# A change to a kernel

A Trainium2 kernel in raw Bass. Each change is traced through the code before it is run; then its result is given, and at the end why.

## The inputs

From the reference program:

~~~python
kernel_name = 'mk_seq_postln_d2_jaxref_r8_2a2c57'
~~~

The reference program's inputs, by name, type and shape:

~~~text
L0_attn_hidden_size: float32 [4, 256, 512]
L0_attn_Wq_c: float32 [192, 512]
L0_attn_bq_c: float32 [192]
L0_attn_Wq_up: float32 [6144, 192]
L0_attn_bq_up: float32 [6144]
L0_attn_Wkv_c: float32 [128, 512]
L0_attn_bkv_c: float32 [128]
L0_attn_Wkv_up: float32 [8192, 64]
L0_attn_bkv_up: float32 [8192]
L0_attn_Wo: float32 [512, 128]
L0_attn_bo: float32 [512]
L0_ffn_gate_wq: int32 [1376, 512]
L0_ffn_up_wq: int32 [1376, 512]
L0_ffn_down_wq: int32 [512, 1376]
L0_ffn_gate_scale: float32 [1376]
L0_ffn_up_scale: float32 [1376]
L0_ffn_down_scale: float32 [512]
L1_attn_wq: float32 [512, 6144]
L1_attn_wkv: float32 [512, 8256]
L1_attn_wo: float32 [4096, 512]
L1_ffn_W: float32 [512, 512]
L1_ffn_b: float32 [512]
L1_ffn_Wq: float32 [256, 512]
L1_ffn_Wk: float32 [256, 512]
L1_ffn_A: float32 [8, 16, 512]
L1_ffn_Bm: float32 [8, 512, 16]
~~~

## The kernel

This version passes the check below. Parts that the changes do not touch are left out, as marked.

~~~python
from contextlib import ExitStack
import numpy as np
import concourse.bass as bass
from concourse import mybir
F32 = mybir.dt.float32
F32R = mybir.dt.float32r
I32 = mybir.dt.int32
ALU = mybir.AluOpType
ACT = mybir.ActivationFunctionType
AX = mybir.AxisListType.X
P = 128
NB, S, HID = 4, 256, 512
T = NB * S
NT = T // P
# ... lines 15 to 17 left out
NH = 32
# ... lines 19 to 25 left out
NG = NH // 2
E, DK, R = 8, 32, 16
W1F = HID + 2 * E * DK + E * R
def f32(ap):
    return ap.bitcast(F32)
def need(eng, sem, value):
    if isinstance(value, int) and value <= 0:
        return
    eng.wait_ge(sem, value)
def loop(eng, n, body):
    body(0)
    with eng.Fori(1, n) as i:
        body(i)
def plain(eng, sem):
    eng.sem_inc(sem, 1)
# ... lines 41 to 47 left out
    def sb(self, name, shape, dt=F32):
        return self.ctx.enter_context(self.nc.sbuf_tensor(f"{self.tag}_{name}", shape, dt))
# ... lines 50 to 53 left out
def build(nc, io):
    with ExitStack() as ctx:
# ... lines 56 to 59 left out
        g["ident"] = k.sb("ident", [P, P])
# ... lines 61 to 90 left out
def attention0_prepare(nc, k, io, g):
    res, ident = g["res"], g["ident"]
# ... lines 93 to 96 left out
    cs = k.sb("cs", [P, NT, P], F32R)
    acc0 = k.ps("acc0")
    acc1 = k.ps("acc1")
    with ExitStack() as ctx:
# ... lines 101 to 106 left out
        bias = t.sb("bias", [P, 3])
        zero = t.sb("zero", [P, P])
        banks = [t.ps(f"b{i}") for i in range(4)]
        s_x, s_w = k.sem("x_in"), k.sem("w_in")
        s_xk = [k.sem(f"xk{i}") for i in range(KC)]
        s_res = k.sem("res_in")
        s_id, s_whi, s_wlo = k.sem("ident"), k.sem("whi"), k.sem("wlo")
# ... lines 114 to 117 left out
        with nc.Block() as block:
            @block.sync
            def _(sp):
                sp.dma_start(wraw[:, :, :], io["w_down0"].rearrange("(c p) n -> p c n", p=P)).then_inc(s_w, 16)
                for c in range(KC):
                    sp.dma_start(xraw[:, c, :], io["xT"][c * P:(c + 1) * P, :]).then_inc(s_xk[c], 16)
                sp.dma_start(bias[:, :], io["b_down0"]).then_inc(s_x, 16)
                sp.dma_start(res[:, :, :], io["x"].rearrange("(t p) n -> p t n", p=P)).then_inc(s_res, 16)
                sp.wait_ge(s_res, 16)
            @block.gpsimd
            def _(pool):
                pool.memset(ident[:, :], 0.0).then_inc(s_id, 1)
                pool.memset(zero[:, :], 0.0).then_inc(s_id, 1)
                pool.wait_ge(s_id, 2)
                pool.affine_select(out=ident[:, :], in_=ident[:, :], compare_op=ALU.not_equal, fill=1.0, base=0,
                                   pattern=[[-1, P]], channel_multiplier=1).then_inc(s_id, 1)
            @block.scalar
            def _(act):
                act.wait_ge(s_w, 16)
# ... lines 137 to 141 left out
                for i, (m, n) in enumerate(chunks):
                    tok = slice(n * HALF, (n + 1) * HALF)
                    act.wait_ge(s_mm, i + 1)
                    if m == 2:
                        act.activation(kvraw[:, tok], banks[i % 2][:, :], ACT.Identity,
                                       bias=bias[:, m:m + 1]).then_inc(s_raw, 1)
                        act.wait_ge(s_raw, n + 1)
                        act.activation(kv[0][:, tok], kvraw[:, tok], ACT.Identity).then_inc(s_hi, 1)
                    else:
                        out = qa[0] if m == 0 else qb
                        act.activation(out[:, tok], banks[i % 2][:, :], ACT.Identity,
                                       bias=bias[:, m:m + 1]).then_inc(s_hi, 1)
                for n in range(2):
                    act.wait_ge(s_tr, n + 1)
                    src = banks[2 + n][:, :].rearrange("p (t l) -> p t l", l=P)
                    act.activation(cs[:, 4 * n:4 * n + 4, 0:KVL], src[:, :, 0:KVL], ACT.Identity).then_inc(s_chi, 1)
            @block.vector
            def _(dve):
                dve.wait_ge(s_whi, 1)
                dve.tensor_tensor(wlo[:, :, :], wraw[:, :, :], f32(whi[:, :, :]), ALU.subtract).then_inc(s_wlo, 1)
                for c in range(KC):
                    dve.wait_ge(s_xhi, c + 1)
                    dve.tensor_tensor(xlo[:, c, :], xraw[:, c, :], f32(xhi[:, c, :]), ALU.subtract).then_inc(s_xlo, 1)
                dve.wait_ge(s_x, 16)
                for i, (m, n) in enumerate(chunks):
                    tok = slice(n * HALF, (n + 1) * HALF)
                    dve.wait_ge(s_hi, i + 1)
                    if m == 2:
                        dve.tensor_tensor(kv[1][:, tok], kvraw[:, tok], f32(kv[0][:, tok]),
                                          ALU.subtract).then_inc(s_lo, 1)
                    else:
                        r = slice(0, P) if m == 0 else slice(QL - P, P)
                        hi, lo = (qa[0], qa[1]) if m == 0 else (qb, qb)
                        dve.scalar_tensor_tensor(out=lo[r, tok], in0=banks[i % 2][r, :], scalar=bias[r, m:m + 1],
                                                 in1=f32(hi[r, tok]), op0=ALU.add, op1=ALU.subtract).then_inc(s_lo, 1)
                for n in range(2):
                    dve.wait_ge(s_chi, n + 1)
                    src = banks[2 + n][:, :].rearrange("p (t l) -> p t l", l=P)
                    dve.tensor_tensor(cs[:, 4 * n:4 * n + 4, KVL:P], src[:, :, 0:KVL],
                                      f32(cs[:, 4 * n:4 * n + 4, 0:KVL]), ALU.subtract).then_inc(s_clo, 1)
            @block.tensor
            def _(pe):
# ... lines 184 to 195 left out
                for n in range(2):
                    for j in range(4):
                        a = (4 * n + j) * P
                        mm = pe.transpose(banks[2 + n][:, j * P:(j + 1) * P], kvraw[:, a:a + P], ident[:, :])
                    mm.then_inc(s_tr, 1)
                for acc in (acc0, acc1):
                    for j in range(4):
                        pe.matmul(acc[:, j * P:(j + 1) * P], zero[:, :], zero[:, :], start=(j == 0), stop=False,
                                  skip_group_check=True)
    return dict(qa=qa, qb=qb, kv=kv, cs=cs, acc=(acc0, acc1))
# ... lines 206 to 211 stand in the diff
        wk = w[:, 2 * P:2 * P + KVL]
        rope = w[:, 2 * P + KVL:2 * P + KVL + 2 * ROPE].rearrange("p (a n) -> p a n", a=2)
        bcols = w[:, W0 - 2:W0]
        wv = t.sb("wv", [P, VH])
        wvs = (t.sb("wv_hi", [P, VH], F32R), t.sb("wv_lo", [P, VH], F32R))
        gm = t.sb("gm", [P, 2, P])
# ... lines 218 to 229 stand in the diff
        bo = t.ps("bo")
        s_w, s_wv, s_tick = k.sem("w0_in"), k.sem("wv_in"), g["tick"]
        s_gmm, s_graw, s_gpool, s_ghi, s_glo = (k.sem(x) for x in ("g_mm", "g_raw", "g_pool", "g_hi", "g_lo"))
        s_qmm, s_qhi, s_qlo = k.sem("q_mm"), k.sem("q_hi"), k.sem("q_lo")
        s_smm, s_max, s_exp, s_inv, s_norm = (k.sem(x) for x in ("s_mm", "s_max", "s_exp", "s_inv", "s_norm"))
# ... lines 235 to 249 stand in the diff
                      .then_inc(s_w, 16)
# ... lines 251 to 273 stand in the diff
                    act.wait_ge(s_graw, h + 1)
                    act.wait_ge(s_gpool, h + 1)
                    act.activation(gms[0][:, :, :], gm[:, :, :], ACT.Identity).then_inc(s_ghi, 1)
                def query(p, par):
                    act.wait_ge(s_qmm, p + 1)
                    act.activation(q[par][0][:, :], bq[:, :], ACT.Identity, bias=gb[:, :]).then_inc(s_qhi, 1)
# ... lines 280 to 316 stand in the diff
                    dve.wait_ge(s_gmm, h + 1)
                    dve.tensor_scalar(gm[:, :, 0:KVL], bq[:, 0:2 * KVL].rearrange("p (a n) -> p a n", a=2), SCALE0,
                                      None, ALU.mult)
                    dve.wait_ge(s_gpool, h + 1)
                    dve.tensor_scalar(gb[0:KVL, :], bq[0:KVL, 2 * KVL:2 * KVL + 1], SCALE0, None,
                                      ALU.mult).then_inc(s_graw, 1)
                def merged_lo(h):
                    dve.wait_ge(s_ghi, h + 1)
                    dve.tensor_tensor(gms[1][:, :, :], gm[:, :, :], f32(gms[0][:, :, :]), ALU.subtract)\
                       .then_inc(s_glo, 1)
                def query(p, par):
                    dve.wait_ge(s_qhi, p + 1)
                    dve.scalar_tensor_tensor(out=q[par][1][:, :], in0=bq[:, :], scalar=gb[:, 0:1],
                                             in1=f32(q[par][0][:, :]), op0=ALU.add, op1=ALU.subtract)\
# ... lines 331 to 379 stand in the diff
                    pe.wait_ge(s_w, 16 * h + 16)
                    need(pe, s_qlo, 2 * h)
                    for a in range(2):
                        pe.matmul(bq[:, a * KVL:(a + 1) * KVL], w[:, a * P:(a + 1) * P], wk, start=(a == 0),
                                  stop=True, skip_group_check=True)
                    pe.matmul(bq[0:KVL, 2 * KVL:2 * KVL + 1], wk, bcols[:, 0:1], start=False, stop=True,
                              skip_group_check=True).then_inc(s_gmm, 1)
                def query(h, p, c):
                    pe.wait_ge(s_glo, h + 1)
                    need(pe, s_qlo, p)
                    tok = slice(c * HALF, (c + 1) * HALF)
                    matmul3(pe, bq[:, :], (gms[0][:, 0, :], gms[1][:, 0, :]), (qa[0][:, tok], qa[1][:, tok]), True,
                            False)
                    pe.matmul(bq[:, :], gms[0][:, 1, :], qb[:, tok], start=False, stop=False, skip_group_check=True)
                    pe.matmul(bq[:, :], gms[1][:, 1, :], qb[:, tok], start=False, stop=True, skip_group_check=True)\
                      .then_inc(s_qmm, 1)
                def scores(s, p, b):
                    pe.wait_ge(s_qlo, p + 1)
                    need(pe, s_exp, s - 1)
                    par = b // 2
                    keys = slice(b * S, (b + 1) * S)
                    for i in range(2):
                        a = (b % 2) * S + i * P
                        m = matmul3(pe, bs[b % 2][:, i * S:(i + 1) * S],
                                    (q[par][0][:, a:a + P], q[par][1][:, a:a + P]),
                                    (kv[0][:, keys], kv[1][:, keys]), i == 0, i == 1)
                    m.then_inc(s_smm, 1)
                def turn(s, b):
                    pe.wait_ge(s_norm, s + 1)
                    need(pe, s_tlo, s - 1)
# ... lines 410 to 416 stand in the diff
                    if b % 2 == 0:
                        need(pe, s_olo, p)
# ... lines 419 to 425 stand in the diff
                def project(h, p, c):
                    pe.wait_ge(s_olo, p + 1)
# ... lines 428 to 459 stand in the diff
        t = Kit(nc, ctx, "o")
        wo = t.sb("wo", [P, HID])
        bv = t.sb("bv", [P, NH])
        bvs = t.sb("bvs", [P, 1])
        bo = t.sb("bo", [P, HID])
        os = t.sb("os", [P, T])
        banks = [t.ps(f"b{i}") for i in range(2)]
        s_in, s_b, s_os, s_pre, s_mm, s_add = (k.sem(x) for x in ("oo_in", "oo_b", "oo_os", "oo_pre", "oo_mm", "oo_add"))
        with nc.Block() as block:
            @block.sync
            def _(sp):
                sp.dma_start(bv[:, :], io["bv0"]).then_inc(s_in, 16)
                sp.dma_start(wo[:, :], io["wo0"]).then_inc(s_in, 16)
                sp.dma_start(bo[:, :], io["bo0"][None, :].to_broadcast([P, HID])).then_inc(s_in, 16)
# ... lines 474 to 479 left out
            def _(dve):
                dve.wait_ge(s_in, 48)
                dve.tensor_reduce(bvs[:, :], bv[:, :], AX, ALU.add).then_inc(s_b, 1)
# ... lines 483 to 487 left out
            def _(act):
                act.wait_ge(s_b, 1)
                for c in range(2):
                    act.activation(os[:, c * HALF:(c + 1) * HALF], acc[c][:, :], ACT.Identity, bias=bvs[:, :])\
# ... lines 492 to 500 left out
def layernorm(nc, k, g, nth):
    res, ident = g["res"], g["ident"]
# ... lines 503 to 510 left out
    s_c, s_st, s_mv, s_add, s_rs, s_xn, s_cp, s_t, s_hi, s_lo = g["ln"].values()
    base = nth * NT
    with nc.Block() as block:
        @block.gpsimd
        def _(pool):
            pool.memset(mh[:, :], -0.5).then_inc(s_c, 1)
            pool.wait_ge(s_c, nth + 1)
            def round_(i):
                for u in range(2):
                    j = 2 * i + u
                    need(pool, s_add, base + j + 1)
                    pool.tensor_tensor(rs[:, :], mv[:, 1:2], mh[:, :], ALU.pow).then_inc(s_rs, 1)
                    need(pool, s_xn, base + j + 1)
                    plain(pool, s_tick)
                    pool.tensor_copy(res[:, bass.ds(j, 1), :].rearrange("p a n -> p (a n)"), xn[:, u, :])\
                        .then_inc(s_cp, 1)
            loop(pool, NT // 2, round_)
        @block.vector
        def _(dve):
            def round_(i):
                for u in range(2):
# ... lines 532 to 542 left out
                    dve.tensor_scalar(xn[:, u, :], row, mv[:, 0:1], rs[:, 0:1], ALU.subtract, ALU.mult)\
                       .then_inc(s_xn, 1)
                    need(dve, s_hi, base + j + 1)
                    dve.tensor_tensor(xlo[:, :, bass.ds(j * P, P)], banks[u][:, :].rearrange("p (c n) -> p c n", c=KC),
                                      f32(xhi[:, :, bass.ds(j * P, P)]), ALU.subtract).then_inc(s_lo, 1)
            loop(dve, NT // 2, round_)
        @block.scalar
        def _(act):
            def round_(i):
                for u in range(2):
                    j = 2 * i + u
                    need(act, s_t, base + j + 1)
                    act.activation(xhi[:, :, bass.ds(j * P, P)], banks[u][:, :].rearrange("p (c n) -> p c n", c=KC),
                                   ACT.Identity).then_inc(s_hi, 1)
            loop(act, NT // 2, round_)
        @block.tensor
        def _(pe):
            def round_(i):
                for u in range(2):
                    j = 2 * i + u
                    need(pe, s_xn, base + j + 1)
                    need(pe, s_lo, base + 2 * i)
                    for c in range(KC):
                        m = pe.transpose(banks[u][:, c * P:(c + 1) * P], xn[:, u, c * P:(c + 1) * P], ident[:, :])
                    m.then_inc(s_t, 1)
            loop(pe, NT // 2, round_)
def ffn0(nc, k, io, g):
# ... lines 570 to 584 left out
    s_whi = [k.sem(f"w{i}_hi") for i in range(3)]
    s_wlo = [k.sem(f"w{i}_lo") for i in range(3)]
# ... lines 587 to 589 left out
    with nc.Block() as block:
        @block.sync
        def _(sp):
            sp.dma_start(gs[:, :], io["gate_scale"]).then_inc(s_sc, 16)
            sp.dma_start(us[:, :], io["up_scale"]).then_inc(s_sc, 16)
            sp.dma_start(ds[:, :], io["down_scale"][None, :].to_broadcast([P, HID])).then_inc(s_sc, 16)
            for c in range(2):
                def round_(i):
                    n = c * NI + i
                    for j in range(3):
                        need(sp, s_wlo[j], n)
                        sp.dma_start(wi[:, j, :], io["w_ffn0"][bass.ds(i, 1), :, j * HID:(j + 1) * HID]
                                     .rearrange("a p n -> (a p) n")).then_inc(s_in[j], 16)
                loop(sp, NI, round_)
        @block.scalar
        def _(act):
# ... lines 606 to 611 left out
            for c in range(2):
                def round_(i):
                    n = c * NI + i
                    whi(0, n)
                    whi(1, n)
                    need(act, s_mm[0], n + 1)
                    need(act, s_h, n)
                    act.activation(act_g[:, :], bg[:, :], ACT.Silu, scale=gs[:, bass.ds(i, 1)]).then_inc(s_sg, 1)
                    need(act, s_h, n + 1)
                    need(act, s_mm[2], n)
                    act.activation(hs[0][:, :], h[:, :], ACT.Identity).then_inc(s_hhi, 1)
                    whi(2, n)
                loop(act, NI, round_)
        @block.vector
        def _(dve):
            dve.wait_ge(s_sc, 48)
            def wlo(j, n):
                dve.wait_ge(s_whi[j], n + 1)
                dve.tensor_tensor(ws[1][:, j, :], wi[:, j, :], f32(ws[0][:, j, :]), ALU.subtract).then_inc(s_wlo[j], 1)
            for c in range(2):
                def round_(i):
                    n = c * NI + i
                    wlo(0, n)
                    wlo(1, n)
                    need(dve, s_sg, n + 1)
                    need(dve, s_mm[1], n + 1)
                    need(dve, s_hlo, n)
                    dve.scalar_tensor_tensor(out=h[:, :], in0=bu[:, :], scalar=us[:, bass.ds(i, 1)], in1=act_g[:, :],
                                             op0=ALU.mult, op1=ALU.mult).then_inc(s_h, 1)
                    need(dve, s_hhi, n + 1)
                    dve.tensor_tensor(hs[1][:, :], h[:, :], f32(hs[0][:, :]), ALU.subtract).then_inc(s_hlo, 1)
                    wlo(2, n)
                loop(dve, NI, round_)
                dve.wait_ge(s_mm[2], (c + 1) * NI)
                for j in range(4):
                    if c or j >= 2:
                        dve.wait_ge(s_res, 4 * c + j - 1)
                    dve.tensor_tensor(y[:, j % 2, :], bd[j][:, :], ds[:, :], ALU.mult).then_inc(s_y, 1)
# ... lines 650 to 657 left out
        def _(pe):
# ... lines 659 to 664 left out
            def down(n, first):
                pe.wait_ge(s_hlo, n + 1)
                pe.wait_ge(s_wlo[2], n + 1)
                for j in range(4):
                    hh = tuple(x[:, j * P:(j + 1) * P] for x in hs)
                    m = matmul3(pe, bd[j][:, :], hh, (ws[0][:, 2, :], ws[1][:, 2, :]), first, False)
                m.then_inc(s_mm[2], 1)
            for c in range(2):
                tok = slice(c * HALF, (c + 1) * HALF)
                def step(i, first=False, second=False):
# ... lines 675 to 679 left out
                    if not first:
                        down(n - 1, second)
                step(0, first=True)
# ... lines 683 to 685 left out
                with pe.Fori(2, NI) as i:
                    step(i)
                down(c * NI + NI - 1, False)
def attention1(nc, k, io, g):
    res, ident = g["res"], g["ident"]
# ... lines 691 to 697 left out
    ws = {n: (k.sb(f"w{n}_hi", [P, m], F32R), k.sb(f"w{n}_lo", [P, m], F32R)) for n, m in PIECES}
    qk = [(k.sb(f"qk{i}_hi", [P, 4, HALF], F32R), k.sb(f"qk{i}_lo", [P, 4, HALF], F32R)) for i in range(2)]
    v = [(k.sb(f"v{i}_hi", [P, 4, 2 * DV], F32R), k.sb(f"v{i}_lo", [P, 4, 2 * DV], F32R)) for i in range(2)]
    oT = [(k.sb(f"oT{i}_hi", [P, 2, HALF], F32R), k.sb(f"oT{i}_lo", [P, 2, HALF], F32R)) for i in range(2)]
    pr = k.sb("pr", [P, 3 * P])
    pt = (k.sb("pt_hi", [P, 3 * P], F32R), k.sb("pt_lo", [P, 3 * P], F32R))
    mask = k.sb("mask", [P, P])
    nmax, rsum, rinv = k.sb("nmax", [P, 2]), k.sb("rsum", [P, 2]), k.sb("rinv", [P, 2])
    bj = [k.ps(f"bj{i}") for i in range(3)]
    bs = [k.ps(f"bs{i}") for i in range(2)]
    bt = k.ps("bt")
# ... lines 709 to 716 left out
    s_smm, s_mk, s_max, s_exp, s_inv, s_norm = (k.sem(x) for x in ("smm", "mk", "max", "exp", "inv", "norm"))
    s_tmm, s_thi, s_tlo, s_pv, s_ohi, s_olo = (k.sem(x) for x in ("tmm", "thi", "tlo", "pv", "ohi", "olo"))
    QK = ("q0", "k0", "q1", "k1")
    def sweep(eng, prologue, body, epilogue):
        for t in range(4):
            prologue(t)
        body(0, True, False)
        with eng.Fori(1, NG - 1) as gr:
            body(gr, False, False)
        body(NG - 1, False, True)
        epilogue()
    with nc.Block() as block:
        @block.sync
        def _(sp):
            def round_(gr):
                for n in ("q0", "k0", "v", "q1", "k1", "o"):
                    m = dict(PIECES)[n]
                    need(sp, s_wlo[n], gr)
                    sp.dma_start(raw[n][:, :], io["w_attn1"][bass.ds(gr, 1), :, off[n]:off[n] + m]
                                 .rearrange("a p n -> (a p) n")).then_inc(s_in[n], 16)
            loop(sp, NG, round_)
        @block.gpsimd
        def _(pool):
# ... lines 740 to 743 left out
            def split(n, gr, used):
# ... lines 745 to 750 left out
                pool.tensor_tensor(ws[n][1][:, :], raw[n][:, :], f32(ws[n][0][:, :]), ALU.subtract)\
                    .then_inc(s_wlo[n], 1)
            def body(gr, last):
                r = 4 + 8 * gr
                if not last:
                    split("q0", gr + 1, [(s_jmm[0], r + 1)])
                    split("k0", gr + 1, [(s_jmm[0], r + 2)])
                    split("v", gr + 1, [(s_jmm[2], r + 2)])
                    split("q1", gr + 1, [(s_jmm[0], r + 3)])
                    split("k1", gr + 1, [(s_jmm[0], r + 4)])
                split("o", gr, [(s_jmm[2], r + 4)])
            for n in ("q0", "k0", "v", "q1", "k1"):
                split(n, 0, [])
            def round_(gr):
                body(gr, False)
            loop(pool, NG - 1, round_)
            body(NG - 1, True)
# ... lines 768 to 775 left out
        def _(pe):
            def project(kind, bank, r, gr, t, c):
# ... lines 778 to 803 left out
            def step(s, r, gr, c, t, has_next, has_prev, attend=True):
# ... lines 805 to 811 left out
                if attend:
# ... lines 813 to 816 left out
                    q = [tuple(x[:, 2 * hd, b * S + i * P:b * S + (i + 1) * P] for x in qk[par]) for i in range(2)]
                    kk = [tuple(x[:, 2 * hd + 1, b * S:b * S + (i + 1) * P] for x in qk[par]) for i in range(2)]
                    matmul3(pe, bs[t % 2][:, 0:P], q[0], kk[0], True, False)
                    matmul3(pe, bs[t % 2][:, P:3 * P], q[1], kk[1], False, True).then_inc(s_smm, 1)
                for bank in range(3):
                    if bank == 1 and attend:
                        pe.wait_ge(s_norm, s + 1)
                        need(pe, s_tlo, s)
                        for i in range(3):
                            m = pe.transpose(bt[:, i * P:(i + 1) * P], pr[:, i * P:(i + 1) * P], ident[:, :])
                        m.then_inc(s_tmm, 1)
                    if bank in kinds:
                        project(kinds[bank], bank, r, *(prv if kinds[bank] == "o" else nxt)[:1], t,
# ... lines 830 to 832 left out
                if attend:
                    pe.wait_ge(s_tlo, s + 1)
                    need(pe, s_olo, s - 1)
                    out = bo[t % 2]
                    for kt in range(2):
                        vv = tuple(x[:, 2 * b + kt, hd * DV:(hd + 1) * DV] for x in v[par])
                        p = tuple(x[:, 2 * kt * P:(2 + kt) * P] for x in pt)
                        m = matmul3(pe, out[:, kt * P:2 * P], vv, p, kt == 0, kt == 1)
                    m.then_inc(s_pv, 1)
            def body(gr, first, last):
                for c in range(2):
                    for t in range(4):
                        s = 8 * gr + 4 * c + t
                        step(s, s + 4, gr, c, t, not (last and c == 1), not (first and c == 0))
            def epilogue():
                for t in (2, 3):
                    r = 8 * NG + 4 + t - 2
                    for bank in (1, 2):
                        if t == 2:
                            pe.wait_ge(s_olo, 8 * NG)
                        project("o", bank, r, NG - 1, t, 1)
            sweep(pe, lambda t: step(None, t, 0, 0, t, True, False, attend=False), body, epilogue)
        @block.scalar
        def _(act):
# ... lines 857 to 864 left out
            def step(s, r, c, t, has_next, has_prev, attend=True):
                hd = t % 2
                if attend:
                    if not (isinstance(s, int) and s == 0):
                        outs(s - 1, (t - 1) % 4, c if t else 1 - c)
                    act.wait_ge(s_max, s + 1)
                    for i in range(2):
                        m = act.activation(pr[:, i * P:(2 * i + 1) * P], bs[t % 2][:, i * P:(2 * i + 1) * P], ACT.Exp,
                                           bias=nmax[:, i:i + 1], accum_out=rsum[:, i:i + 1])
# ... lines 874 to 879 left out
                if attend:
                    act.wait_ge(s_tmm, s + 1)
                    act.activation(pt[0][:, :], bt[:, 0:3 * P], ACT.Identity).then_inc(s_thi, 1)
# ... lines 883 to 885 left out
            def outs(s, t, c):
                act.wait_ge(s_pv, s + 1)
                b, hd = t // 2, t % 2
                act.activation(oT[c][0][:, hd, b * S:(b + 1) * S], bo[t % 2][:, 0:S], ACT.Identity)\
                   .then_inc(s_ohi, 1)
            def body(gr, first, last):
                for c in range(2):
                    for t in range(4):
                        s = 8 * gr + 4 * c + t
                        step(s, s + 4, c, t, not (last and c == 1), not (first and c == 0))
            sweep(act, lambda t: step(None, t, 0, t, True, False, attend=False), body,
                  lambda: outs(8 * NG - 1, 3, 1))
        @block.vector
        def _(dve):
            hi_count = {0: 0, 1: 0, 2: 0}
            def store(kind, bank, r, gr, t, c):
                if kind == "qk":
                    dve.wait_ge(s_jhi[0], r + 1)
                    if t % 2 == 0:
                        m = dve.scalar_tensor_tensor(out=qk[c][1][:, t, :], in0=bj[0][:, :], scalar=SCALE1,
                                                     in1=f32(qk[c][0][:, t, :]), op0=ALU.mult, op1=ALU.subtract)
                    else:
                        m = dve.tensor_tensor(qk[c][1][:, t, :], bj[0][:, :], f32(qk[c][0][:, t, :]), ALU.subtract)
                elif kind == "v":
                    dve.wait_ge(s_jhi[bank], (r - t) // 2 + t + 1)
                    j = 2 * t + bank - 1
                    m = dve.tensor_tensor(v[c][1][:, j, :], bj[bank][:, 0:2 * DV], f32(v[c][0][:, j, :]),
                                          ALU.subtract)
# ... lines 914 to 918 left out
            def outs(s, t, c):
                dve.wait_ge(s_ohi, s + 1)
                b, hd = t // 2, t % 2
                dve.tensor_tensor(oT[c][1][:, hd, b * S:(b + 1) * S], bo[t % 2][:, 0:S],
                                  f32(oT[c][0][:, hd, b * S:(b + 1) * S]), ALU.subtract).then_inc(s_olo, 1)
            def step(s, r, c, t, has_next, has_prev, attend=True):
                kinds = dict((bank, kind) for kind, bank in proj_kinds(t, has_next, has_prev))
                if attend:
                    if not (isinstance(s, int) and s == 0):
                        outs(s - 1, (t - 1) % 4, c if t else 1 - c)
                    dve.wait_ge(s_smm, s + 1)
                    sc = bs[t % 2][:, :].rearrange("p (a n) -> p a n", n=S)
                    both = mask[:, :][:, None, :].to_broadcast([P, 2, P])
                    dve.tensor_tensor(sc[:, :, 0:P], sc[:, :, 0:P], both, ALU.add).then_inc(s_mk, 1)
                    dve.wait_ge(s_mk, s + 1)
                    dve.tensor_reduce(nmax[:, 0:1], bs[t % 2][:, 0:P], AX, ALU.max, negate=True)
# ... lines 935 to 937 left out
                    dve.reciprocal(rinv[:, :], rsum[:, :]).then_inc(s_inv, 1)
                    dve.wait_ge(s_inv, s + 1)
                    dve.tensor_scalar(pr[:, 0:P], pr[:, 0:P], rinv[:, 0:1], None, ALU.mult)
                    dve.tensor_scalar(pr[:, P:3 * P], pr[:, P:3 * P], rinv[:, 1:2], None, ALU.mult)\
                       .then_inc(s_norm, 1)
                for bank in range(3):
                    if bank == 1 and attend:
                        dve.wait_ge(s_thi, s + 1)
                        dve.tensor_tensor(pt[1][:, :], bt[:, 0:3 * P], f32(pt[0][:, :]), ALU.subtract)\
                           .then_inc(s_tlo, 1)
# ... lines 948 to 953 left out
            def body(gr, first, last):
                for c in range(2):
                    for t in range(4):
                        s = 8 * gr + 4 * c + t
                        step(s, s + 4, c, t, not (last and c == 1), not (first and c == 0))
# ... lines 959 to 965 left out
def ffn1(nc, k, io, g):
    res, ident = g["res"], g["ident"]
# ... lines 968 to 997 left out
    with nc.Block() as block:
        @block.sync
        def _(sp):
            sp.dma_start(wraw[:, :, :], io["w_ffn1"].rearrange("(c p) n -> p c n", p=P)).then_inc(s_in, 16)
            sp.dma_start(braw[:, :], io["bm1"]).then_inc(s_in, 16)
            sp.dma_start(bb[:, :], io["b1"][None, :].to_broadcast([P, HID])).then_inc(s_in, 16)
            def round_(i):
                need(sp, s_yo, i + 1)
                sp.dma_start(out[bass.ds(i, 1), :, :].rearrange("a p n -> (a p) n"), yo[:, :]).then_inc(s_out, 16)
            loop(sp, NT, round_)
            sp.wait_ge(s_out, 16 * NT)
        @block.gpsimd
        def _(pool):
# ... lines 1011 to 1013 left out
            def round_(i):
                need(pool, s_v, 2 * i + 1)
                pool.tensor_tensor(rs[:, :], mv[:, 1:2], mh[:, :], ALU.pow).then_inc(s_rs, 1)
                need(pool, s_x, i + 1)
                pool.tensor_tensor(xb[:, :], x[:, :], bb[:, :], ALU.add).then_inc(s_xb, 1)
                need(pool, s_v, 2 * i + 2)
                pool.tensor_tensor(rs2[:, :], mv2[:, 1:2], mh[:, :], ALU.pow).then_inc(s_rs2, 1)
            loop(pool, NT, round_)
        @block.scalar
        def _(act):
# ... lines 1024 to 1028 left out
            def round_(i):
                need(act, s_tx, i + 1)
                act.activation(xT[0][:, :], bx[:, :], ACT.Identity).then_inc(s_xhi, 1)
                need(act, s_qk, i + 1)
                act.activation(qs[:, :], bqk[:, 0:E * DK], ACT.Identity).then_inc(s_q, 1)
                need(act, s_d, ND * i + 7)
                act.activation(ex[:, :], sc[:, :], ACT.Exp, bias=nms[:, :], scale=inv, accum_out=sm[:, :])\
                   .then_inc(s_ex, 1)
                need(act, s_tw, i + 1)
                act.activation(whT[0][:, :], bw[:, 0:P], ACT.Identity).then_inc(s_whT, 1)
            loop(act, NT, round_)
        @block.vector
        def _(dve):
            for c in range(KC):
                dve.wait_ge(s_whi, c + 1)
                dve.tensor_tensor(ws[1][:, c, :], wraw[:, c, :], f32(ws[0][:, c, :]), ALU.subtract).then_inc(s_wlo, 1)
            dve.wait_ge(s_whi, KC + 1)
            dve.tensor_tensor(bm[1][:, :], braw[:, :], f32(bm[0][:, :]), ALU.subtract).then_inc(s_wlo, 1)
            def round_(i):
# ... lines 1048 to 1059 left out
                dve.tensor_scalar(x[:, :], row, mv[:, 0:1], rs[:, 0:1], ALU.subtract, ALU.mult).then_inc(s_x, 1)
                need(dve, s_xhi, i + 1)
                dve.tensor_tensor(xT[1][:, :], bx[:, :], f32(xT[0][:, :]), ALU.subtract).then_inc(s_xlo, 1)
# ... lines 1063 to 1072 left out
                dve.tensor_tensor(wh[:, :, :], bh[:, 0:P].rearrange("p (e r) -> p e r", e=E),
                                  gate[:, :][:, :, None].to_broadcast([P, E, R]), ALU.mult).then_inc(s_wh, 1)
                need(dve, s_whT, i + 1)
                dve.tensor_tensor(whT[1][:, :], bw[:, 0:P], f32(whT[0][:, :]), ALU.subtract).then_inc(s_whl, 1)
# ... lines 1077 to 1088 left out
        def _(pe):
# ... lines 1090 to 1095 left out
            def round_(i):
# ... lines 1097 to 1105 left out
                pe.transpose(bw[:, 0:P], wh[:, :, :].rearrange("p e r -> p (e r)"), ident[:, :]).then_inc(s_tw, 1)
# ... lines 1107 to 1111 left out
def _lay_out(i):
# ... lines 1113 to 1126 left out
    bias = np.zeros((NH, P, 2), f)
# ... lines 1128 to 1175 left out
~~~

## The check

Each version is built for the chip and then run in the instruction-level simulator with its race detector on. The run must end, and the outputs must be finite and agree with the reference within bounds. A version can fail by a data race, a semaphore race, a deadlock, NaN or inf, wrong values, a read of memory that it has not written, or a refusal by the build. The simulator fills memory that was never written with NaN and refuses most reads of bytes that still belong to an earlier tile.

## Change 1, to the kernel above

~~~diff
--- before.py
+++ after.py
@@ -206,6 +206,7 @@
 def attention0_heads(nc, k, io, g, lat):
     qa, qb, kv, cs, acc = lat["qa"], lat["qb"], lat["kv"], lat["cs"], lat["acc"]
     ident = g["ident"]
+    NS, NPAIR = NB * NH, 2 * NH
     with ExitStack() as ctx:
         t = Kit(nc, ctx, "h")
         w = t.sb("w", [P, W0])
@@ -218,12 +219,12 @@
         gms = (t.sb("gm_hi", [P, 2, P], F32R), t.sb("gm_lo", [P, 2, P], F32R))
         gb = t.sb("gb", [P, 1])
         q = [(t.sb(f"q{i}_hi", [P, HALF], F32R), t.sb(f"q{i}_lo", [P, HALF], F32R)) for i in range(2)]
-        pr = [t.sb(f"pr{i}", [P, 2, S]) for i in range(2)]
-        pt = [(t.sb(f"pt{i}_hi", [P, 2, S], F32R), t.sb(f"pt{i}_lo", [P, 2, S], F32R)) for i in range(2)]
         o = [(t.sb(f"o{i}_hi", [P, HALF], F32R), t.sb(f"o{i}_lo", [P, HALF], F32R)) for i in range(2)]
-        nmax = [t.sb(f"nmax{i}", [P, 2]) for i in range(2)]
-        rsum = [t.sb(f"rsum{i}", [P, 2]) for i in range(2)]
-        rinv = [t.sb(f"rinv{i}", [P, 2]) for i in range(2)]
+        pr = [t.sb(f"pr{i}", [P, 2, S]) for i in range(NB)]
+        pt = [(t.sb(f"pt{i}_hi", [P, 2, S], F32R), t.sb(f"pt{i}_lo", [P, 2, S], F32R)) for i in range(NB)]
+        nmax = [t.sb(f"nmax{i}", [P, 2]) for i in range(NB)]
+        rsum = [t.sb(f"rsum{i}", [P, 2]) for i in range(NB)]
+        rinv = [t.sb(f"rinv{i}", [P, 2]) for i in range(NB)]
         bq = t.ps("bq")
         bs = [t.ps(f"bs{i}") for i in range(2)]
         bt = [t.ps(f"bt{i}") for i in range(2)]
@@ -235,15 +236,26 @@
         s_tmm, s_thi, s_tlo = k.sem("t_mm"), k.sem("t_hi"), k.sem("t_lo")
         s_pv, s_ohi, s_olo = k.sem("pv"), k.sem("o_hi"), k.sem("o_lo")
         s_wvh, s_wvl, s_om = k.sem("wv_hi"), k.sem("wv_lo"), k.sem("om")
-        def sweep(eng, body):
-            body(0, True, False)
-            with eng.Fori(1, NH - 1) as h:
-                body(h, False, False)
-            body(NH - 1, False, True)
+        def has(x, n):
+            return not isinstance(x, int) or 0 <= x < n
+        def sweep(round_):
+            def head(h):
+                for b in range(NB):
+                    round_(h, b)
+            head(0)
+            head(1)
+            return head
+        def run(eng, round_):
+            head = sweep(round_)
+            with eng.Fori(2, NH - 1) as h:
+                head(h)
+            head(NH - 1)
+            head(NH)
+            round_(NH + 1, 0)
         with nc.Block() as block:
             @block.sync
             def _(sp):
-                def round_(h):
+                def fetch(h):
                     need(sp, s_graw, h)
                     need(sp, s_gpool, h)
                     sp.dma_start(w[:, :], io["w_head0"][bass.ds(h, 1), :, :].rearrange("a p n -> (a p) n"))\
@@ -251,23 +263,38 @@
                     need(sp, s_wvl, h)
                     sp.dma_start(wv[:, :], io["wv_head0"][bass.ds(h, 1), :, :].rearrange("a p n -> (a p) n"))\
                       .then_inc(s_wv, 16)
-                loop(sp, NH, round_)
+                loop(sp, NH, fetch)
             @block.gpsimd
             def _(pool):
-                def round_(h):
-                    need(pool, s_w, 16 * h + 16)
+                def rope_part(h):
+                    pool.wait_ge(s_w, 16 * h + 16)
                     need(pool, s_glo, h)
                     need(pool, s_qlo, 2 * h)
                     plain(pool, s_tick)
                     pool.tensor_scalar(gm[:, :, KVL:P], rope, SCALE0, None, ALU.mult)
                     pool.tensor_scalar(gb[:, :], bcols[:, 1:2], SCALE0, None, ALU.mult).then_inc(s_gpool, 1)
-                    need(pool, s_wv, 16 * h + 16)
+                def split_wv(h):
+                    pool.wait_ge(s_wv, 16 * h + 16)
                     need(pool, s_om, 2 * h)
                     plain(pool, s_tick)
                     pool.tensor_copy(wvs[0][:, :], wv[:, :]).then_inc(s_wvh, 1)
-                    need(pool, s_wvh, h + 1)
+                    pool.wait_ge(s_wvh, h + 1)
                     pool.tensor_tensor(wvs[1][:, :], wv[:, :], f32(wvs[0][:, :]), ALU.subtract).then_inc(s_wvl, 1)
-                loop(pool, NH, round_)
+                def norm(s, b):
+                    pool.wait_ge(s_inv, s + 1)
+                    pool.tensor_tensor(pr[b][:, :, :], pr[b][:, :, :],
+                                       rinv[b][:, :][:, :, None].to_broadcast([P, 2, S]), ALU.mult)\
+                        .then_inc(s_norm, 1)
+                def round_(h, b):
+                    s = 4 * h + b
+                    if has(s - 1, NS):
+                        norm(s - 1, (b - 1) % 4)
+                    if b == 0 and has(h + 1, NH):
+                        rope_part(h + 1)
+                    if b == 1 and has(h - 1, NH):
+                        split_wv(h - 1)
+                rope_part(0)
+                run(pool, round_)
             @block.scalar
             def _(act):
                 def merged(h):
@@ -280,37 +307,34 @@
                 def exps(s, b):
                     act.wait_ge(s_max, s + 1)
                     for i in range(2):
-                        m = act.activation(pr[b % 2][:, i, :], bs[b % 2][:, i * S:(i + 1) * S], ACT.Exp,
-                                           bias=nmax[b % 2][:, i:i + 1], accum_out=rsum[b % 2][:, i:i + 1])
+                        m = act.activation(pr[b][:, i, :], bs[b % 2][:, i * S:(i + 1) * S], ACT.Exp,
+                                           bias=nmax[b][:, i:i + 1], accum_out=rsum[b][:, i:i + 1])
                     m.then_inc(s_exp, 1)
                 def probs(s, b):
                     act.wait_ge(s_tmm, s + 1)
-                    act.activation(pt[b % 2][0][:, :, :], bt[b % 2][:, :].rearrange("p (a n) -> p a n", a=2),
+                    act.activation(pt[b][0][:, :, :], bt[b % 2][:, :].rearrange("p (a n) -> p a n", a=2),
                                    ACT.Identity).then_inc(s_thi, 1)
                 def outs(p, par):
                     act.wait_ge(s_pv, 2 * p + 2)
                     act.activation(o[par][0][:, :], bo[:, :], ACT.Identity).then_inc(s_ohi, 1)
-                def body(h, first, last):
-                    for b in range(NB):
-                        s = 4 * h + b
-                        if b == 1:
-                            query(2 * h + 1, 1)
-                        if b == 3 and not last:
-                            query(2 * h + 2, 0)
+                def round_(h, b):
+                    s = 4 * h + b
+                    if b == 0 and has(2 * h + 1, NPAIR) and not (isinstance(h, int) and h == 0):
+                        query(2 * h + 1, 1)
+                    if b == 2 and has(2 * h + 2, NPAIR):
+                        query(2 * h + 2, 0)
+                    if b % 2 and has(2 * h - 2 + b // 2, NPAIR):
+                        outs(2 * h - 2 + b // 2, b // 2)
+                    if has(s - 2, NS):
+                        probs(s - 2, (b - 2) % 4)
+                    if has(s, NS):
                         exps(s, b)
-                        if not (first and b == 0):
-                            probs(s - 1, (b - 1) % 4)
-                        if b == 1 and not first:
-                            outs(2 * h - 1, 1)
-                        if b == 3:
-                            outs(2 * h, 0)
-                        if b == 2 and not last:
-                            merged(h + 1)
+                    if b == 1 and has(h + 1, NH):
+                        merged(h + 1)
                 merged(0)
                 query(0, 0)
-                sweep(act, body)
-                probs(4 * NH - 1, 3)
-                outs(2 * NH - 1, 1)
+                query(1, 1)
+                run(act, round_)
             @block.vector
             def _(dve):
                 def merged_raw(h):
@@ -331,49 +355,42 @@
                        .then_inc(s_qlo, 1)
                 def maxes(s, b):
                     dve.wait_ge(s_smm, s + 1)
-                    dve.tensor_reduce(nmax[b % 2][:, :], bs[b % 2][:, :].rearrange("p (a n) -> p a n", a=2), AX,
+                    dve.tensor_reduce(nmax[b][:, :], bs[b % 2][:, :].rearrange("p (a n) -> p a n", a=2), AX,
                                       ALU.max, negate=True).then_inc(s_max, 1)
-                def norm(s, b):
+                def inverse(s, b):
                     dve.wait_ge(s_exp, s + 1)
-                    dve.reciprocal(rinv[b % 2][:, :], rsum[b % 2][:, :]).then_inc(s_inv, 1)
-                    dve.wait_ge(s_inv, s + 1)
-                    for i in range(2):
-                        m = dve.tensor_scalar(pr[b % 2][:, i, :], pr[b % 2][:, i, :], rinv[b % 2][:, i:i + 1], None,
-                                              ALU.mult)
-                    m.then_inc(s_norm, 1)
+                    dve.reciprocal(rinv[b][:, :], rsum[b][:, :]).then_inc(s_inv, 1)
                 def probs(s, b):
                     dve.wait_ge(s_thi, s + 1)
-                    dve.tensor_tensor(pt[b % 2][1][:, :, :], bt[b % 2][:, :].rearrange("p (a n) -> p a n", a=2),
-                                      f32(pt[b % 2][0][:, :, :]), ALU.subtract).then_inc(s_tlo, 1)
+                    dve.tensor_tensor(pt[b][1][:, :, :], bt[b % 2][:, :].rearrange("p (a n) -> p a n", a=2),
+                                      f32(pt[b][0][:, :, :]), ALU.subtract).then_inc(s_tlo, 1)
                 def outs(p, par):
                     dve.wait_ge(s_ohi, p + 1)
                     dve.tensor_tensor(o[par][1][:, :], bo[:, :], f32(o[par][0][:, :]), ALU.subtract)\
                        .then_inc(s_olo, 1)
-                def body(h, first, last):
-                    for b in range(NB):
-                        s = 4 * h + b
-                        if b == 1:
-                            query(2 * h + 1, 1)
-                        if b == 2 and not last:
-                            merged_raw(h + 1)
-                        if b == 3 and not last:
-                            query(2 * h + 2, 0)
+                def round_(h, b):
+                    s = 4 * h + b
+                    if has(s - 1, NS):
+                        inverse(s - 1, (b - 1) % 4)
+                    if has(s, NS):
                         maxes(s, b)
-                        norm(s, b)
-                        if not (first and b == 0):
-                            probs(s - 1, (b - 1) % 4)
-                        if b == 1 and not first:
-                            outs(2 * h - 1, 1)
-                        if b == 3:
-                            outs(2 * h, 0)
-                        if b == 2 and not last:
-                            merged_lo(h + 1)
+                    if b == 1 and has(h + 1, NH):
+                        merged_raw(h + 1)
+                    if b == 0 and has(2 * h + 1, NPAIR) and not (isinstance(h, int) and h == 0):
+                        query(2 * h + 1, 1)
+                    if b == 2 and has(2 * h + 2, NPAIR):
+                        query(2 * h + 2, 0)
+                    if b % 2 and has(2 * h - 2 + b // 2, NPAIR):
+                        outs(2 * h - 2 + b // 2, b // 2)
+                    if has(s - 2, NS):
+                        probs(s - 2, (b - 2) % 4)
+                    if b == 1 and has(h + 1, NH):
+                        merged_lo(h + 1)
                 merged_raw(0)
                 merged_lo(0)
                 query(0, 0)
-                sweep(dve, body)
-                probs(4 * NH - 1, 3)
-                outs(2 * NH - 1, 1)
+                query(1, 1)
+                run(dve, round_)
             @block.tensor
             def _(pe):
                 def merge(h):
@@ -410,7 +427,7 @@
                     for kt in range(2):
                         for i in range(2):
                             m = pe.transpose(bt[b % 2][:, kt * S + i * P:kt * S + (i + 1) * P],
-                                             pr[b % 2][:, i, kt * P:(kt + 1) * P], ident[:, :])
+                                             pr[b][:, i, kt * P:(kt + 1) * P], ident[:, :])
                     m.then_inc(s_tmm, 1)
                 def values(s, p, b):
                     pe.wait_ge(s_tlo, s + 1)
@@ -419,7 +436,7 @@
                     out = bo[:, (b % 2) * S:(b % 2 + 1) * S]
                     for kt in range(2):
                         for j in range(2):
-                            m = pe.matmul(out, cs[:, 2 * b + kt, :], pt[b % 2][j][:, kt, :],
+                            m = pe.matmul(out, cs[:, 2 * b + kt, :], pt[b][j][:, kt, :],
                                           start=(b % 2 == 0 and kt == 0 and j == 0), stop=(kt == 1 and j == 1),
                                           skip_group_check=True)
                     m.then_inc(s_pv, 1)
@@ -428,32 +445,29 @@
                     pe.wait_ge(s_wvl, h + 1)
                     matmul3(pe, acc[c][:, :], (wvs[0][:, :], wvs[1][:, :]), (o[c][0][:, :], o[c][1][:, :]), False,
                             False).then_inc(s_om, 1)
-                def body(h, first, last):
-                    for b in range(NB):
-                        s = 4 * h + b
-                        if b == 1:
-                            query(h, 2 * h + 1, 1)
-                        if b == 3 and not last:
-                            query(h + 1, 2 * h + 2, 0)
-                        scores(s, 2 * h + b // 2, b)
-                        if not (first and b == 0):
-                            turn(s - 1, (b - 1) % 4)
-                        if not (first and b < 2):
-                            values(s - 2, 2 * h + b // 2 - 1, (b - 2) % 4)
-                        if b == 0 and not first:
-                            project(h - 1, 2 * h - 2, 0)
-                        if b == 1 and not last:
-                            merge(h + 1)
-                        if b == 2 and not first:
-                            project(h - 1, 2 * h - 1, 1)
+                def round_(h, b):
+                    s = 4 * h + b
+                    if has(s + 1, NS):
+                        scores(s + 1, 2 * h + (b + 1) // 2, (b + 1) % 4)
+                    if b == 3 and has(h + 1, NH):
+                        query(h + 1, 2 * h + 3, 1)
+                    if b == 0 and has(h - 2, NH):
+                        project(h - 2, 2 * h - 3, 1)
+                    if b == 2 and has(h - 1, NH):
+                        project(h - 1, 2 * h - 2, 0)
+                    if has(s - 1, NS):
+                        turn(s - 1, (b - 1) % 4)
+                    if has(s - 3, NS):
+                        values(s - 3, 2 * h + (b - 3) // 2, (b - 3) % 4)
+                    if b == 0 and has(h + 1, NH):
+                        merge(h + 1)
+                    if b == 1 and has(h + 1, NH):
+                        query(h + 1, 2 * h + 2, 0)
                 merge(0)
                 query(0, 0, 0)
-                sweep(pe, body)
-                turn(4 * NH - 1, 3)
-                values(4 * NH - 2, 2 * NH - 1, 2)
-                project(NH - 1, 2 * NH - 2, 0)
-                values(4 * NH - 1, 2 * NH - 1, 3)
-                project(NH - 1, 2 * NH - 1, 1)
+                query(0, 1, 1)
+                scores(0, 0, 0)
+                run(pe, round_)
 def attention0_out(nc, k, io, g, lat):
     res, acc = g["res"], lat["acc"]
     with ExitStack() as ctx:
~~~

### Trace

1. Hunks in order.
- Adds `NS` = 128, `NPAIR` = 64.
- `pr`, `pt`, `nmax`, `rsum`, `rinv` go from 2 to 4 slots; PSUM `bq`, `bs`, `bt`, `bo` unchanged.
- `sweep` rebuilt; `has`, `run` added: heads 0, 1, loop 2..30, heads 31, 32, round (33,0).
- Sync: `round_` renamed `fetch`.
- GpSimd: `rope_part`, `split_wv`, new `norm` (`pr`, `rinv`, `s_inv`, `s_norm`), new schedule.
- Scalar: slot `b` for `pr`, `pt`, `nmax`, `rsum`; new schedule.
- Vector: `norm` shrinks to `inverse`; new schedule.
- Tensor: slot `b` in `turn`, `values`; new schedule.

2. Bounds. `has` is true for a loop variable; for h in 2..30, h-2 ≥ 0, h+1 ≤ 31 and 2h+3 ≤ 63, all in range. The peeled heads give 128 scores, 64 queries, 64 projects; the last, `project(31,63,1)`, sits in round (33,0). Counts agree across engines.

3. Legality and space. GpSimd `norm` touches only SBUF, fp32. SBUF grows by 4 KiB (`pr`) plus 8 KiB (`pt`) per partition; the total cannot be formed because the other allocations are left out. PSUM stays at 8 banks.

4. Per-round order, s = 4h+b.
- PE (h,0): scores(4h+1), project(2h-3), turn(4h-1), values(4h-3), merge(h+1).
- PE (h,1): scores(4h+2), turn(4h), values(4h-2), query(2h+2).
- PE (h,2): scores(4h+3), project(2h-2), turn(4h+1), values(4h-1).
- PE (h,3): scores(4h+4), query(2h+3), turn(4h+2), values(4h).
- ACT (h,1): outs(2h-2), probs(4h-1), exps(4h+1), merged(h+1).
- DVE (h,1): inverse(4h), maxes(4h+1), merged_raw(h+1), outs(2h-2), probs(4h-1), merged_lo(h+1).
- Pool: norm(s-1), then rope_part(h+1) at b=0, split_wv(h-1) at b=1.

5. Does the first trip deadlock? PE (0,0): scores(1) needs `s_qlo` ≥ 1; merge(1) needs `s_w` ≥ 32 and `s_qlo` ≥ 2, both from the prologues. PE (0,1): scores(2) needs `s_exp` ≥ 1; turn(0) needs norm(0), Pool (0,1), which needs inverse(0), the first item of DVE (0,1). query(2) needs `s_glo` ≥ 2: merged_lo(1) needs merged(1) in ACT (0,1), after exps(1), which needs maxes(1), ahead of merged_raw(1) on DVE. The chain resolves.

6. Does a middle trip deadlock?
- merge(h+1) needs `s_qlo` ≥ 2h+2: DVE query(2h+1) in (h,0) follows maxes(4h); PE issued query(2h+1) in (h-1,3). Met.
- values(4h-2) opens pair p = 2h-1 and waits `s_olo` ≥ 2h-1, outs(2h-2) in (h,1). ACT does it first in its round and needs `s_pv` ≥ 4h-2, values(4h-3) in PE (h,0). DVE's preceding merged_raw(h+1) waits `s_gpool` ≥ h+2; rope_part(h+1) needs norm(4h-1), `s_glo` ≥ h+1 and `s_qlo` ≥ 2h+2, all earlier. Met.
- values(4h) waits outs(2h-1): ACT (h,3) needs `s_pv` ≥ 4h, values(4h-1) in PE (h,2). Met.
- split_wv(h-1) needs `s_om` ≥ 2h-2, project(2h-3) in PE (h,0); project(2h-2) in PE (h,2) needs `s_wvl` ≥ h. No cycle.
- Sync: `fetch(h)` blocks on `s_wvl` ≥ h before fetch(h+1) can load `w`. `s_wvl` ≥ h comes from split_wv(h-1) in Pool (h,1). But rope_part(h+1) in Pool (h,0) waits `s_w` ≥ 16(h+1)+16, the `w` load of fetch(h+1). This needs numbers.

7. Running it. fetch(0): `need(sp, s_graw, 0)` is skipped, `w` loads (`s_w` = 16), `need(sp, s_wvl, 0)` is skipped, `wv` loads (`s_wv` = 16). fetch(1): waits `s_graw` ≥ 1 and `s_gpool` ≥ 1, loads `w` (`s_w` = 32), then `need(sp, s_wvl, h)` waits `s_wvl` ≥ 1. The `w` load of fetch(2) stands behind that wait in the sync engine's single instruction stream.

GpSimd in order: rope_part(0); (0,0): rope_part(1), waits `s_w` ≥ 32, met; (0,1): norm(0), and `has(h - 1, NH)` is false for h = 0, so no split; (0,2): norm(1); (0,3): norm(2); (1,0): norm(3), then rope_part(2) with `pool.wait_ge(s_w, 16 * h + 16)`, `s_w` ≥ 48. The first `split_wv(0)`, the only source of `s_wvl`, comes in (1,1), after that wait.

The cycle: sync waits `s_wvl` ≥ 1; `s_wvl` rises only in split_wv(0); GpSimd reaches it only after `s_w` ≥ 48; `s_w` reaches 48 only by the fetch(2) load, which sync issues only after its `s_wvl` wait. In the earlier code GpSimd split `wv` for head h in the same round as its rope part, so `s_wvl` = 1 came before any wait on `s_w` ≥ 32. The diff's context lines show `fetch` otherwise unchanged. The split_wv line of step 6 considered only the tensor side and is overruled here: this cycle holds on every schedule.

8. Where the others stop. PE in (1,0) runs scores(5), turn(3), values(1), then merge(2) blocks on `s_w` ≥ 48. DVE blocks in (1,1) at merged_raw(2), `s_gmm` ≥ 3. ACT blocks in (1,1) at merged(2). Only accesses before these points can produce an earlier fault.

9. Does anything race earlier?
- `bq`: PE query(1) waits `s_qlo` ≥ 1; merge(1) waits `s_qlo` ≥ 2. query(2) waits `s_glo` ≥ 2, downstream of merged_raw(1)'s reads through `s_graw`, `s_ghi`. query(3) waits `s_qlo` ≥ 3.
- `q[0]` rewritten by ACT query(2) after `s_qmm` ≥ 3; the readers scores(0), scores(1) precede query(2) on PE, and the Trainium skill, "TensorE: Matmul & The Clock Gate", states that matmuls finish in program order. `q[1]` by query(3) follows scores(2), scores(3) the same way.
- `gms`: merged(1) waits `s_graw` ≥ 2, behind merge(1), which waited `s_qlo` ≥ 2, behind query(1)'s completion.
- `gm[:, :, 0:KVL]`: merged_raw(1) follows merge(1), whose `s_qlo` ≥ 2 descends from query(1), which waited `s_glo` ≥ 1.
- `gb`: rope_part(1) waits `s_qlo` ≥ 2; the next readers are query(2), behind `s_glo` ≥ 2.
- `w`: fetch(1) waits `s_graw` ≥ 1 and `s_gpool` ≥ 1.
- `pr[0]`: exps(4) waits `s_max` ≥ 5, behind scores(4) in PE (0,3), issued after turn(0) in (0,1). `norm` reads `pr[b]` after `s_inv`, which follows `s_exp`.
- `rinv[0]`: inverse(4) follows exps(4), scores(4), and turn(0)'s wait on `s_norm` ≥ 1. `rsum[0]` follows through norm(0)'s wait on `s_inv`.
- `nmax[0]`, `bs[0]`: scores(4) waits `s_exp` ≥ 3.
- `pt[0]`: probs(4) would need turn(4) in PE (1,1), never reached.
- `bt`: turn(s) waits `s_tlo` ≥ s-1, the last reader of that bank.
- `bo`: outs(0) waits `s_pv` ≥ 2; values(2) lies past the block.

10. Weighing. Every reuse reached before the stall is covered by a wait chain, and each semaphore has a single incrementing engine; `s_w` and `s_wv` carry one transfer at a time. The cycle of step 7 among sync's `need(sp, s_wvl, h)`, GpSimd's wait on `s_w` ≥ 48 and the deferred `split_wv(0)` is certain regardless of timing. The forecast is a deadlock in the second head of `attention0_heads`.

Verdict before the run: it deadlocks (chance of passing: 2 in 100).

### Result

The version deadlocked.

~~~text
DeadlockException: Deadlock detected!
simulate(): machine quiescent with 17 timeline(s) still parked — deadlock:
  core 0 I-294: parked on SemWait { wait: SyncWait { sync_type: semaphore, id: 130, ant_name: Some("a_w0_in"), wait_mode: sem_ge_imm, wait_value: Some(48), wait_reg: None }, receive_overhead_ns: 8 }
  core 0 I-427: parked on SemWait { wait: SyncWait { sync_type: semaphore, id: 133, ant_name: Some("a_g_raw"), wait_mode: sem_ge_imm, wait_value: Some(3), wait_reg: None }, receive_overhead_ns: 4 }
  core 0 I-5199: parked on SemWait { wait: SyncWait { sync_type: semaphore, id: 152, ant_name: Some("a_wv_lo"), wait_mode: sem_ge_reg, wait_value: None, wait_reg: Some("SP_SP_loop_fori_252_i_snap_255") }, receive_overhead_ns: 0 }
  core 0 I-598: parked on SemWait { wait: SyncWait { sync_type: semaphore, id: 132, ant_name: Some("a_g_mm"), wait_mode: sem_ge_imm, wait_value: Some(3), wait_reg: None }, receive_overhead_ns: 7 }
[cut]
~~~

## Trying a fix

Step 7 found it: `a_wv_lo` holds SP before the third `w` load, so `a_w0_in` never reaches 48; `a_g_mm` and `a_g_raw` ≥ 3 are consequences (message cut). `split_wv(h - 1)` must precede `rope_part(h + 1)` on GpSimd; swapping them leaves `fetch` alone.

~~~diff
--- before.py
+++ after.py
@@ -290,8 +290,8 @@
                     if has(s - 1, NS):
                         norm(s - 1, (b - 1) % 4)
+                    if b == 0 and has(h - 1, NH):
+                        split_wv(h - 1)
                     if b == 0 and has(h + 1, NH):
                         rope_part(h + 1)
-                    if b == 1 and has(h - 1, NH):
-                        split_wv(h - 1)
                 rope_part(0)
                 run(pool, round_)
~~~

`split_wv(h - 1)` now releases `s_wvl` ≥ h before GpSimd asks for the next `w`. Its new risk is `s_om` ≥ 2h-2, but project(2h-3) precedes merge(h+1) in PE (h,0) and needs only outs(2h-3) and the previous split. The peeled ends still give 32 splits. Slot reuse in `pr`, `pt`, `q`, `o` and `bo` follows wait chains in later heads too; a hidden race there is the remaining, smaller doubt. Chance of passing: 90 in 100.

The patched version passed the check.

The run confirms that the swap ends the deadlock; it was not run on a chip. It cures the cycle, but `rope_part(h + 1)` now also waits for `s_om` ≥ 2h-2. Splitting the `wv` load out of `fetch` is another place to mend, so "must precede" holds only with `fetch` unchanged. "needs only outs(2h-3) and the previous split" is false: scores(4h+1), with its `s_exp` wait, stands ahead in PE (h,0).

## Why change 1 failed

The rule follows from the code: an engine runs its stream in order, so a blocked wait also holds back every later load in that stream, even one into another buffer. The same `fetch` lines were safe in the original kernel, where GpSimd split head h's `wv` before waiting for head h+1's `w`.

A chip would hang too (not run): the Trainium skill, "Debugging Trainium Hangs", lists unsatisfiable semaphore waits as a cause of hangs.

The trace in hindsight. Step 7 decided it, with the right cycle, and step 8 gave the right stall values.

Step 5, "`s_w` ≥ 32 and `s_qlo` ≥ 2, both from the prologues", is false for `s_w`: 32 comes from fetch(1) in the sync loop.

Step 6, "Met" for merge(h+1) and "all earlier. Met" for rope_part(h+1), is false: both also wait for `s_w` ≥ 16h+32, which at h = 1 is 48 and is never reached. Step 7 overruled only the `split_wv` line.

Step 3 left the space total open because it needs left-out lines; the build accepted the kernel. No race was reported before the stall, and the patched version ran past it without one.

To carry over. When a pipeline is re-skewed so that a consumer runs later, run the unchanged DMA-issuing loop again by hand. A buffer-free wait there holds back every load issued after it, so check that the engine which releases that wait does not first wait for one of those loads, itself or through another engine.
